# A change to a kernel

A Trainium2 kernel in raw Bass. Each change is traced through the code before it is run; then its result is given, and at the end why.

## The inputs

From the reference program:

~~~python
kernel_name = 'mk_adaln_ffn_d2_seqx_r8_3b3c16'
~~~

The reference program's inputs, by name, type and shape:

~~~text
x: float32 [32, 32, 256]
itok_B_0_7: int32 [32]
L0_cond_weights: float32 [8, 32, 32]
L0_ffn_Wr: float32 [8, 256]
L0_ffn_Wg: float32 [8, 176, 256]
L0_ffn_Wu: float32 [8, 176, 256]
L0_ffn_Wd: float32 [8, 256, 176]
L1_cond_Wg: float32 [256, 1024]
L1_cond_Wu: float32 [256, 1024]
L1_cond_Wd: float32 [1024, 256]
L1_cond_Ag: float32 [8, 256, 16]
L1_cond_Bg: float32 [8, 16, 1024]
L1_cond_Au: float32 [8, 256, 16]
L1_cond_Bu: float32 [8, 16, 1024]
L1_cond_Ad: float32 [8, 1024, 16]
L1_cond_Bd: float32 [8, 16, 256]
L1_ffn_router_w: float32 [16, 256]
L1_ffn_w_gate: float32 [16, 256, 176]
L1_ffn_w_up: float32 [16, 256, 176]
L1_ffn_w_down: float32 [16, 176, 256]
L1_ffn_sh_gate: float32 [256, 704]
L1_ffn_sh_up: float32 [256, 704]
L1_ffn_sh_down: float32 [704, 256]
L1_ffn_sh_gate_w: float32 [256, 1]
~~~

## The kernel

This version passes the check below. Parts that the changes do not touch are left out, as marked.

~~~python
from contextlib import ExitStack
import numpy as np
import concourse.bass as bass
from concourse import mybir
F32 = mybir.dt.float32
F32R = mybir.dt.float32r
BF16 = mybir.dt.bfloat16
I32 = mybir.dt.int32
U32 = mybir.dt.uint32
ALU = mybir.AluOpType
ACT = mybir.ActivationFunctionType
AX_X = mybir.AxisListType.X
P = 128
H = 256
KH = H // P
B, S = 32, 32
N = B * S
NT = N // P
HALF = N // 2
BG = P // S
SUBJ = 8
RANK = 16
I_EXP = 176
E0, K0 = 8, 2
CAP = max(1, int(1.25 * (N * 2 / E0)))
E1, K1 = 16, 4
I_SH = 704
LOGIT1 = E1 + 2
I_COND = 1024
L0, COND, SH = 0, 1, 2
STAGES = (L0, COND, SH)
NC = {L0: E0 * I_EXP // P, COND: I_COND // P, SH: -(-I_SH // P)}
C0 = {st: sum(NC[o] for o in STAGES if o < st) for st in STAGES}
SLOT_TILES = N * K1 // P + E1 - 1
RING = 4
XG = 16
AHEAD = XG + 2
HALF_I = I_EXP // 2
GU_N = 2 * I_EXP
SLOT_COLS = SLOT_TILES + SLOT_TILES % 2
ROUTE_N = 2 * SLOT_COLS
NA = 4
OH_HALF = K1 // 2
ON_PE = 5
LATE = (2, 3, 0, 1)
KIN = {st: KH + (st == COND) for st in STAGES}
MOUT = {st: KH + (st == COND) for st in STAGES}
WIDTH = {st: (2 * KIN[st] + MOUT[st]) * P for st in STAGES}
WMAX = max(WIDTH.values())
SH_TAIL = I_SH - (NC[SH] - 1) * P
assert 2 * SH_TAIL == P
SM_A = 0
SM_BD = SM_A + KH * 2 * P
SM_SPLIT = SM_BD + H
SM_R0 = 0
SM_R1 = SM_R0 + KH * E0
R_N = SM_R1 + KH * LOGIT1
WD_CUT = -(-K1 * NT * (SLOT_COLS + ROUTE_N) // (4 * H))
WD_EXPERTS = ((WD_CUT, E1), (0, WD_CUT))
X_TOK_AT = 6 * 2 * H
CS_ID, CS_TRI, CS_N = 0, P, 2 * P
CB_F, CB_HI, CB_LO, CB_N = 0, E0, 2 * E0, 3 * E0
SPREAD = 2
CI_IOTA, CI_BLK, CI_AD = 0, E1, E1 + BG
CI_N = CI_AD + 4
CT_LT, CT_THR = 0, E1 * E1
CT_ROW = CT_THR + NT
CT_TILE = CT_ROW + P
CT_TOK = CT_TILE + SLOT_COLS
CT_DUMP = CT_TOK + NT * K1
CT_P1 = CT_DUMP + SLOT_TILES
CT_N = CT_P1 + 1
W1_PIECES = NC[COND]
W1_EXP = E1 // W1_PIECES
SPLIT_EXP = 2
W1_SPLITS = E1 // SPLIT_EXP
GU1_FIRST = W1_SPLITS // 2
GU1_LAST = 2
def build(nc, d):
    with ExitStack() as ctx:
        def sb(name, shape, dt=F32):
            return ctx.enter_context(nc.sbuf_tensor(name, shape, dt))
        def sem(name):
            return ctx.enter_context(nc.semaphore(name))
# ... lines 85 to 90 left out
        cst1 = sb("cst1", [P, CT_N])
        def sb_under(name, shape, dt):
            with nc.sbuf_tensor(name, shape, dt) as store:
                return store
# ... lines 95 to 103 left out
        w1_dn = sb("w1_dn", [P, E1 * 2 * H])
        def carve(store, sizes):
            at, parts_of = 0, []
            for n in sizes:
                parts_of.append(store[:, at:at + n])
                at += n
            return parts_of
# ... lines 111 to 146 left out
        r_gate, r_top, r_idx = (v.rearrange("p (t e) -> p t e", t=NT) for v in carve(r_choose, [NT * E1, NT * 8, NT * 8]))
# ... lines 148 to 160 left out
        first = sb("first", [P, E1])
        slot = sb("slot", [P, NT, E1])
        slot_k = sb("slot_k", [P, K1, NT])
        slot_i = sb("slot_i", [P, K1, NT], I32)
        place_i = sb("place_i", [P, 2, K1, NT], I32)
        place = sb("place", [P, 2, K1, NT], BF16)
        row_e = sb("row_e", [P, P, NT], BF16)
        tile_e = sb("tile_e", [P, SLOT_COLS, NT], BF16)
        planes = sb("planes", [P, K1, NT], BF16)
        got = sb("got", [P, SLOT_TILES])
        own_f = sb("own_f", [1, SLOT_TILES])
        own = sb("own", [1, SLOT_TILES], I32)
        empty = sb("empty", [P, SLOT_TILES])
        choice = sb("choice", [P, SLOT_TILES], I32)
        y_row = sb("y_row", [P, SLOT_TILES])
        get_i = sb("get_i", [P, SLOT_TILES], I32)
        get = sb("get", [P, SLOT_TILES], I32)
        put = sb("put", [P, SLOT_TILES], U32)
        w_raw = [sb(f"w_raw{i}", [P, WMAX]) for i in range(2)]
        w_hi = [sb(f"w_hi{i}", [P, WMAX], F32R) for i in range(2)]
        w_lo = [sb(f"w_lo{i}", [P, WMAX], F32R) for i in range(2)]
        silu = [sb(f"silu{i}", [P, HALF]) for i in range(2)]
        hid = [sb(f"hid{i}", [P, HALF]) for i in range(2)]
        hid_parts = sb_under("hid_parts", [P, 4 * HALF], F32)
        hid_hi = [sb(f"hid_hi{i}", [P, HALF], F32R) for i in range(2)]
        hid_lo = [sb(f"hid_lo{i}", [P, HALF], F32R) for i in range(2)]
        oh_row = oh_row_store.rearrange("p (r k t) -> p r k t", k=K1, t=NT)
        oh_tile, oh_val = carve(oh_val_store, [K1 * NT * SLOT_COLS, K1 * NT * ROUTE_N])
        oh_tile = oh_tile.rearrange("p (c k t) -> p c k t", k=K1, t=NT)
        oh_val = oh_val.rearrange("p (j c k t) -> p j c k t", j=2, k=K1, t=NT)
        wide = slice(WIDTH[SH], WIDTH[SH] + H)
        xg = carve(sb("xg", [P, 2 * H]), [H] * 2) + [w[i][:, wide] for w in (w_raw, w_hi, w_lo) for i in range(2)]
        xg += [wsel[:].rearrange("p t d -> p (t d)"), wsub[:].rearrange("p s d -> p (s d)"), r_cmp[:].rearrange("p e f -> p (e f)")]
        xg += carve(r_oh[:].rearrange("p k t e -> p (k t e)"), [H] * 2) + [r_lg_ex[:, 0:H], r_choose[:]]
        xg = [v.bitcast(F32) for v in xg] + [row_e[:, 0:P // 2].rearrange("p r t -> p (r t)").bitcast(F32)]
        xgT_f = sb_under("xgT_f", [P, 4 * H], F32)
        xgT = sb("xgT", [P, 4 * H], F32R)
        xgT_hi, xgT_lo = (carve(xgT[:, i * 2 * H:(i + 1) * 2 * H], [H] * 2) for i in range(2))
        t_silu = [silu[i][:, 0:I_EXP] for i in range(2)]
        t_hid = [hid[i][:, 0:I_EXP] for i in range(2)]
        t_hidT = [sb(f"t_hidT{i}", [HALF_I, 2, P]) for i in range(2)]
        t_out = [w_raw[i][:, q * H:(q + 1) * H] for i, q in ((0, 1), (1, 0), (1, 1), (0, 0))]
        def base(t, n=1):
            s, b, at = t // (NT // 2), t % (NT // 2) // 2, t % 2 * H
            return xT[:, b, s * HALF + at:s * HALF + at + n * H]
# ... lines 206 to 211 left out
        def bank(name):
            return ctx.enter_context(nc.psum_tensor(name, [P, 512], F32))
        Y = [[bank(f"y{m}{s}") for s in range(2)] for m in range(KH)]
        GU = [[bank(f"gu{s}{j}") for j in range(2)] for s in range(2)]
        HA = GU[1]
# ... lines 217 to 223 left out
        out_ps = [Y[0][i][:, 0:H] for i in range(2)]
        s_in = {k: sem("in_" + k) for k in ("cst", "idx", "small", "wsub", "xtok0", "xtok1", "xT", "cst0", "cst1", "routers", "idx_t", "sel")}
        s_raw = [sem(f"raw_landed{i}") for i in range(2)]
        s_comb = [sem(f"comb_landed{i}") for i in range(2)]
        s_scr = sem("scratch_written")
        s_w1 = [sem(f"w1_split_landed{k}") for k in range(W1_PIECES)]
        s_w1d, s_gu1h, s_gu1l = sem("w1_down_landed"), sem("w1_hi1_ready"), sem("w1_lo1_ready")
        s_w1h, s_w1l = sem("w1_hi_ready"), sem("w1_lo_ready")
        s_x2t, s_x2c, s_x2 = sem("x2_turned"), sem("x2_in_sbuf"), sem("x2_in_dram")
        s_ohs, s_slot, s_ids = sem("slot_onehots"), sem("slots_done"), sem("ids_ready")
        s_sgp, s_sgb = sem("sg_spread"), sem("sg_spread_in_sbuf")
        s_bt, s_bc = sem("base_turned"), sem("base_in_sbuf")
        t_get = sem("get_ready")
        t_in = [sem(f"tile_landed{i}") for i in range(XG)]
        t_xT = sem("tile_turned")
        t_xh, t_xl = sem("tile_turned_hi"), sem("tile_turned_lo")
        t_gu, t_act, t_hd = sem("tile_gate_up"), sem("tile_silu"), sem("tile_hid")
        t_hT, t_hTs = sem("tile_hid_turned"), sem("tile_hid_sbuf")
        t_dn, t_put = sem("tile_down"), sem("tile_out_ready")
        s_y = [sem(f"choice_rows_written{j}") for j in range(RING)]
        s_fin, s_fadd = [sem(f"choices_landed{t}") for t in range(NT)], [sem(f"choices_added{t}") for t in range(NT)]
        s_out = sem("out_written")
        s_whi, s_whd = sem("w_hi_ready"), sem("w_hi_down_ready")
        s_wg, s_w = sem("w_gate_up_split"), sem("w_split")
        s_small = sem("small_split")
# ... lines 249 to 268 left out
        def diag(t, k):
            at = ((t - ON_PE) * K1 + k) * P
            return diags[:, at:at + P]
        def half(s):
            return slice(s * HALF, (s + 1) * HALF)
        def comb_rows(c):
            first, last = c * P // I_EXP, ((c + 1) * P - 1) // I_EXP
            cut = P // 2 if first == last else last * I_EXP - c * P
            return ((first, 0, cut), (last, cut, P))
        def pair(st, n, s):
            return GU[s if st == L0 or isinstance(n, int) and n == 2 * C0[COND] + 1 else 0]
        def run_tiles(step):
            for i in range(SLOT_TILES):
                step(i, i % RING)
        def gu_cols(st):
            return slice(0, 2 * KIN[st] * P)
        def split_cols(q):
            return slice(q * SPLIT_EXP * GU_N, (q + 1) * SPLIT_EXP * GU_N)
        def last_cols(q):
            n = (W1_SPLITS - GU1_FIRST) * SPLIT_EXP * GU_N // GU1_LAST
            return slice(E1 * GU_N - (GU1_LAST - q) * n, E1 * GU_N - (GU1_LAST - q - 1) * n)
        def dn_cols(st):
            return slice(2 * KIN[st] * P, WIDTH[st])
        def select_subject(eng, t):
            dim = [P, t.stop - t.start, S, SUBJ]
            return eng.tensor_tensor(wsel8[:, t], wsub[:].rearrange("p s d -> p d s").unsqueeze(1).broadcast_to(dim),
                                     subj_oh[:, t].unsqueeze(2).broadcast_to(dim), ALU.mult)
        tail_cols = slice(0, KH * P)
        late_ps = [[GU[0][1], GU[1][1]], [GU[0][0], GU[1][0]], [GU[0][0]] * 2, [GU[1][0]] * 2]
        def rows(tail):
            return slice(SH_TAIL if tail else 0, P)
        def tile(i):
            return bass.ds(i, 1)
        def isa(i, lo):
            return not isinstance(i, int) or i >= lo
        def below(i, hi):
            return not isinstance(i, int) or i < hi
        def run_chunks(st, first, last, chunk):
            for c in range(first, last):
                chunk(C0[st] + c, (C0[st] + c) % 2)
        def wait_pos(eng, s, v):
            if not isinstance(v, int) or v > 0:
                eng.wait_ge(s, v)
        @block.sync
        def _(sp):
# ... lines 314 to 318 left out
            def raw(st, c, par):
                wait_pos(sp, s_w, c - 1)
                sp.dma_start(w_raw[par][:, 0:WIDTH[st]], d["w"][st][bass.ds(c - C0[st], 1)]
                             .rearrange("a p n -> (a p) n")).then_inc(s_raw[par], 16)
            def raw_first(st):
                for c in range(C0[st], C0[st] + 2):
                    raw(st, c, c % 2)
            def combs(st, c, par):
                wait_pos(sp, s_h, 2 * c - 2)
                for e, a, b in comb_rows(c):
                    sp.dma_start(comb_b[par][a:b], d["scr"][e:e + 1, :].unsqueeze(1).broadcast_to([1, b - a, N])
                                 ).then_inc(s_comb[par], 16)
# ... lines 331 to 339 left out
            sp.wait_ge(s_cmbF, 2)
            sp.dma_start(d["scr"], combT[0:E0, :]).then_inc(s_scr, 16)
            sp.wait_ge(s_scr, 16)
            def l0_chunk(c, par):
                combs(L0, c, par)
                raw(L0, c + 2, par)
            for c in range(2, NC[L0] - 2):
                l0_chunk(c, c % 2)
            for c in range(NC[L0] - 2, NC[L0]):
                combs(L0, c, c % 2)
            sp.dma_start(cst1[:], d["cst1"]).then_inc(s_in["cst1"], 16)
            raw_first(COND)
            sp.wait_ge(s_h, 2 * NC[L0])
            def w1_piece(k):
                n = W1_EXP * GU_N
                sp.dma_start(w1_raw[:, k * n:(k + 1) * n], d["w1_gu"][:, k * n:(k + 1) * n]).then_inc(s_w1[k], 16)
                at = E1 * GU_N + k * n
                sp.dma_start(w1_raw1[:, k * n:(k + 1) * n], d["w1_gu"][:, at:at + n]).then_inc(s_w1[k], 16)
            def cond_chunk(c, par):
                raw(COND, c, par)
                w1_piece(c - C0[COND])
# ... lines 361 to 367 left out
            sp.wait_ge(s_x2c, 4)
            sp.dma_start(d["x2"].rearrange("(t p) h -> p t h", p=P), x_tok[:]).then_inc(s_x2, 16)
            raw(SH, C0[SH] + 4, C0[SH] % 2)
            sp.wait_ge(s_bd, 2)
            sp.wait_ge(s_x2, 16)
            def w1_dn_piece(k):
                w = slice(*(e * 2 * H for e in WD_EXPERTS[k]))
                sp.dma_start(w1_dn[0:HALF_I, w], d["w1_dn"][:, w]).then_inc(s_w1d, 16)
# ... lines 376 to 380 left out
            for w in (tail_cols, dn_cols(SH)):
                sp.dma_start(w_raw[par][:, w], d["w"][SH][c - C0[SH], :, w]).then_inc(s_raw[par], 16)
            for j in range(RING):
                sp.wait_ge(s_y[j], 16 * len(range(j, SLOT_TILES, RING)))
            for t in range(NT):
                sp.dma_start(y_in[t], d["y_k"][0:N * K1].rearrange("(n k) h -> n k h", k=K1)[t * P:(t + 1) * P]
# ... lines 387 to 392 left out
        def _(pool):
            pool.wait_ge(s_in["wsub"], 16)
            pool.wait_ge(s_soh, 1)
            select_subject(nc.gpsimd, slice(NT // 2, NT)).then_inc(s_ws8, 1)
            def low(st, c, par):
                for rounded, split, w in ((s_whi, s_wg, gu_cols(st)), (s_whd, s_w, dn_cols(st))):
                    pool.wait_ge(rounded, c + 1)
                    nc.gpsimd.tensor_tensor(w_lo[par][:, w], w_raw[par][:, w], w_hi[par][:, w].bitcast(F32),
                                            ALU.subtract).then_inc(split, 1)
            low(L0, 0, 0)
            low(L0, 1, 1)
            pool.wait_ge(s_in["small"], 16)
            nc.gpsimd.tensor_copy(small_hi[:], small).then_inc(s_small, 1)
            pool.wait_ge(s_small, 1)
            nc.gpsimd.tensor_tensor(small_lo[:], small, small_hi[:].bitcast(F32),
                                    ALU.subtract).then_inc(s_small, 1)
            run_chunks(L0, 2, NC[L0], lambda c, par: low(L0, c, par))
            def w1_low(q):
                pool.wait_ge(s_w1h, q + 1)
                w = split_cols(q)
                nc.gpsimd.tensor_tensor(w1_lo[:, w], w1_raw[:, w], w1_hi[:, w].bitcast(F32),
                                        ALU.subtract).then_inc(s_w1l, 1)
            def gu1_low(q):
                pool.wait_ge(s_gu1h, q + 1)
                w = split_cols(q)
                nc.gpsimd.tensor_tensor(w1_lo1[:, w], w1_raw1[:, w], w1_hi1[:, w].bitcast(F32),
                                        ALU.subtract).then_inc(s_gu1l, 1)
            for k in range(NC[COND]):
                low(COND, C0[COND] + k, (C0[COND] + k) % 2)
                if k:
                    w1_low(k - 1)
                if 1 <= k <= GU1_FIRST:
                    gu1_low(k - 1)
            low(SH, C0[SH], C0[SH] % 2)
            w1_low(NC[COND] - 1)
            for k in range(1, 3):
                low(SH, C0[SH] + k, (C0[SH] + k) % 2)
            def gather(i, j):
                if i >= XG:
                    pool.wait_ge(t_xT, i - XG + 1)
                nc.gpsimd.indirect_dma_start(xg[j], None, d["x2"], bass.IndirectOffsetOnAxis(ap=get[:, i:i + 1], axis=0)
                                             ).then_inc(t_in[j], 16)
            def scatter(i, j):
                pool.wait_ge(t_put, i + 1)
                nc.gpsimd.indirect_dma_start(d["y_k"], bass.IndirectOffsetOnAxis(ap=put[:, i:i + 1], axis=0), t_out[j], None
                                             ).then_inc(s_y[j], 16)
            def step(i, j):
                scatter(i, j)
                if i < SLOT_TILES - AHEAD:
                    gather(i + AHEAD, (i + AHEAD) % XG)
            pool.wait_ge(s_x2, 16)
            pool.wait_ge(t_get, 1)
            for i in range(AHEAD):
                gather(i, i % XG)
            for i in range(SLOT_TILES):
                step(i, i % RING)
        @block.scalar
        def _(act):
            A = nc.scalar
            def round_gate_up(st, c, par):
                act.wait_ge(s_raw[par], 8 * (c - par) + 16)
                wait_pos(act, s_d if st == COND else s_u, 2 * c - 2)
                w = gu_cols(st)
                A.activation(w_hi[par][:, w], w_raw[par][:, w], ACT.Copy).then_inc(s_whi, 1)
            def round_down(st, c, par):
                wait_pos(act, s_d, 2 * c - 2)
                w = dn_cols(st)
                A.activation(w_hi[par][:, w], w_raw[par][:, w], ACT.Copy).then_inc(s_whd, 1)
            def round_weights(st, c, par):
                round_gate_up(st, c, par)
                round_down(st, c, par)
            def silu_of(st, n, s, tail=False):
                act.wait_ge(*((s_u, n + 1) if tail else (s_g, n + 1)))
                wait_pos(act, s_prod, n - 1)
                gate = pair(st, n, s)[s if tail else 0][0:SH_TAIL if tail else P]
                A.activation(silu[s][rows(tail)], gate, ACT.Silu).then_inc(s_silu, 1)
            def hid_high(st, n, s, tail=False):
                if st == L0:
                    act.wait_ge(s_h, n + 1)
                else:
                    act.wait_ge(s_prod, n + 1)
                wait_pos(act, s_d, n - 1)
                A.activation(hid_hi[s][rows(tail)], hid[s][rows(tail)], ACT.Copy).then_inc(s_hh, 1)
            def chunk_of(st, nxt=None):
                def chunk(c, par):
                    for s in range(2):
                        silu_of(st, 2 * c + s, s)
                        hid_high(st, 2 * c + s, s)
                        if s == (nxt == COND):
                            round_weights(st if nxt is None else nxt, c + 1, 1 - par)
                return chunk
            def units(st, first):
                run_chunks(st, first, NC[st] - 1, chunk_of(st))
                c = C0[st] + NC[st] - 1
                chunk_of(st, st + 1)(c, c % 2)
# ... lines 488 to 497 left out
            act.wait_ge(s_rlg, 1)
            A.activation(r_ex[:, :, 0:E0], r_lg[:, :, 0:E0], ACT.Exp).then_inc(s_exp, 1)
            for n in range(4):
                silu_of(L0, n, n % 2)
                if n == 1:
                    for s in range(2):
                        act.wait_ge(s_cmbS, s + 1)
                        A.activation(combT[0:E0, half(s)], combT_ps[s][0:E0, :], ACT.Copy).then_inc(s_cmbF, 1)
                if n == 2:
                    round_gate_up(L0, 2, 0)
# ... lines 508 to 523 left out
            def w1_high(q):
                act.wait_ge(s_w1[q], 32)
                w = split_cols(q)
                A.activation(w1_hi[:, w], w1_raw[:, w], ACT.Copy).then_inc(s_w1h, 1)
            def gu1_high(w):
                A.activation(w1_hi1[:, w], w1_raw1[:, w], ACT.Copy).then_inc(s_gu1h, 1)
# ... lines 530 to 543 left out
            def turned(b):
                act.wait_ge(s_x2t, b + 1)
                A.activation(x_tok[:, 2 * b:2 * b + 2].rearrange("p t h -> p (t h)"), turn_ps[:],
                             ACT.Copy).then_inc(s_x2c, 1)
            def turned_in(i, par):
                act.wait_ge(t_xT, i + 1)
                if isa(i, 2):
                    act.wait_ge(t_gu, i - 1)
                A.activation(xgT_hi[par], xgT_ps[par], ACT.Copy).then_inc(t_xh, 1)
            def shared(k, s, behind_silu=None):
                silu_of(SH, 2 * (c + k) + s, s)
                if behind_silu:
                    behind_silu()
                hid_high(SH, 2 * (c + k) + s, s)
            def gate_spread(s):
                act.wait_ge(s_sgp, s + 1)
                A.activation(sg_b[:, half(s)], turn_ps[:], ACT.Copy).then_inc(s_sgb, 1)
            def sized(f, k):
                f(SH, c + k, (c + k) % 2)
# ... lines 563 to 585 left out
            def step(i, j):
                par = j % 2
                act.wait_ge(t_gu, i + 1)
                if isa(i, 2):
                    act.wait_ge(t_hd, i - 1)
                A.activation(t_silu[par], gu_ps[par][:, 0:I_EXP], ACT.Silu).then_inc(t_act, 1)
                if below(i, SLOT_TILES - 1):
                    turned_in(i + 1, 1 - par)
                if isinstance(i, int) and 1 <= i < 3:
                    act.wait_ge(s_bt, i)
                    for b in range(2):
                        t = (i - 1) * NT // 2 + 2 * b
                        A.activation(base(t, 2), Y[b][i - 1][:],
                                     ACT.Copy).then_inc(s_bc, 1)
                if isinstance(i, int) and i == 2:
                    par = (c + 5) % 2
                    act.wait_ge(s_raw[par], 8 * (c + 5 - par) + 32)
                    act.wait_ge(s_u, 2 * (c + NA))
                    A.activation(w_hi[par][:, tail_cols], w_raw[par][:, tail_cols], ACT.Copy).then_inc(s_whi, 1)
            run_tiles(step)
            act.wait_ge(t_hd, SLOT_TILES)
# ... lines 607 to 619 left out
        def _(dve):
            count = [0]
            def chain(ins):
                count[0] += 1
                ins.then_inc(s_chain, 1)
                dve.wait_ge(s_chain, count[0])
            V = nc.vector
# ... lines 627 to 630 left out
            V.tensor_tensor(subj_oh[:], cst0[:, CI_IOTA:CI_IOTA + SUBJ].unsqueeze(1).broadcast_to([P, NT, SUBJ]),
                            idx_t[:].unsqueeze(2).broadcast_to([P, NT, SUBJ]), ALU.is_equal).then_inc(s_soh, 1)
            dve.wait_ge(s_soh, 1)
            dve.wait_ge(s_in["wsub"], 16)
            for q in range(4):
# ... lines 636 to 642 left out
                V.tensor_tensor(wblk[:, t], wsel[:, t].unsqueeze(2).broadcast_to(dim),
                                blkm.unsqueeze(1).unsqueeze(3).broadcast_to(dim), ALU.mult).then_inc(s_blk, 1)
            dve.wait_ge(s_in["idx"], 16)
            chain(V.tensor_copy(idx_f[:], idx_i[:]))
            V.tensor_scalar(lmask[:], idx_f[:], cst0[:, CI_AD:CI_AD + 1], None, ALU.is_equal).then_inc(s_cb16, 1)
            dve.wait_ge(s_in["cst"], 16)
            V.tensor_copy(tri[:], cst[:, CS_TRI:CS_TRI + P]).then_inc(s_cb16, 1)
# ... lines 650 to 652 left out
            def act_low(base, src):
                for s in range(2):
                    for m in range(KH):
                        dve.wait_ge(s_acth, base + s * KH + m + 1)
                        V.tensor_tensor(act_lo[:, m, half(s)], src(m, s), act_hi[:, m, half(s)].bitcast(F32),
                                        ALU.subtract).then_inc(s_actl, 1)
            def shift(lg, ne):
                chain(V.reduce_max(r_max[:], lg, axis=AX_X))
                return V.tensor_tensor(r_lg[:, :, 0:ne], lg, r_max[:].unsqueeze(2).broadcast_to([P, NT, ne]),
                                       ALU.subtract)
            def softmax(ne, j):
                dve.wait_ge(s_exp, j)
                chain(V.reduce_sum(r_sum[:], r_ex[:, :, 0:ne], axis=AX_X))
                chain(V.reciprocal(r_rec[:], r_sum[:]))
                chain(V.tensor_tensor(r_gate[:, :, 0:ne], r_ex[:, :, 0:ne],
                                      r_rec[:].unsqueeze(2).broadcast_to([P, NT, ne]), ALU.mult))
# ... lines 669 to 678 left out
            def onehot(out, ne, k):
                iota = cst0[:, CI_IOTA:CI_IOTA + ne].unsqueeze(1).broadcast_to([P, NT, ne])
                return V.tensor_tensor(out[:, k, :, 0:ne], iota,
                                       r_idf[:, :, k].unsqueeze(2).broadcast_to([P, NT, ne]), ALU.is_equal)
            def comb_out():
                for s in range(2):
                    dve.wait_ge(s_cmbT, s + 1)
                    V.tensor_copy(combT_r[0:CB_N, half(s)], combT_ps[s][0:CB_N, :]).then_inc(s_cmbS, 1)
            def product(st, n, s, out, tail=False):
                dve.wait_ge(s_u, n + 1)
                dve.wait_ge(s_silu, n + 1)
                up = pair(st, n, s)[s if tail else 1]
                V.tensor_tensor(out[rows(tail)], silu[s][rows(tail)], up[rows(tail)], ALU.mult).then_inc(s_prod, 1)
            def weigh(st, c, par, s, src):
                dve.wait_ge(s_prod, 2 * c + s + 1)
                if isinstance(c, int) and c < SPREAD:
                    dve.wait_ge(s_sprS, 2 * c + s + 1)
                else:
                    dve.wait_ge(s_comb[par], 16 * (c - par))
                V.tensor_tensor(hid[s][:], src[:], comb_b[par][:, half(s)], ALU.mult).then_inc(s_h, 1)
            def hid_low(n, s, tail=False):
                dve.wait_ge(s_hh, n + 1)
                wait_pos(dve, s_d, n - 1)
                V.tensor_tensor(hid_lo[s][rows(tail)], hid[s][rows(tail)], hid_hi[s][rows(tail)].bitcast(F32),
                                ALU.subtract).then_inc(s_hl, 1)
            def unit(st, c, par, s, tail=False):
                n = 2 * c + s
                product(st, n, s, prod[s] if st == L0 else hid[s], tail)
                if st == L0:
                    weigh(st, c, par, s, prod[s])
                hid_low(n, s, tail)
            def units(st, first):
                run_chunks(st, first, NC[st], lambda c, par: [unit(st, c, par, s) for s in range(2)])
            act_low(0, lambda m, s: act_f[:, m, half(s)])
            dve.wait_ge(s_logit, 1)
            shift(logit_ps[:, 0:NT * E0].rearrange("p (t e) -> p t e", t=NT), E0).then_inc(s_rlg, 1)
            softmax(E0, 1)
            top(E0)
            onehot(r_ohb, E0, 0)
            onehot(r_ohb, E0, 1).then_inc(s_oh, 1)
            product(L0, 0, 0, prod[0])
            dve.wait_ge(s_oh, 1)
# ... lines 721 to 749 left out
            for s in range(2):
                dve.wait_ge(s_d, 2 * C0[COND] - 1 + s)
                for m in range(KH):
                    V.tensor_tensor(xT[:, m, half(s)], xT[:, m, half(s)], Y[m][s][:], ALU.add).then_inc(s_x1, 1)
                for m in range(KH):
                    dve.wait_ge(s_acth, 4 + s * KH + m + 1)
# ... lines 756 to 758 left out
            def keep_adapter(j, s, ps):
                mask = lmask[:, s * B // 2:(s + 1) * B // 2].unsqueeze(2).broadcast_to([P, B // 2, S])
                V.tensor_tensor(la[:, j, half(s)].rearrange("p (b t) -> p b t", t=S),
                                ps[:].rearrange("p (b t) -> p b t", t=S), mask, ALU.mult).then_inc(s_lam, 1)
            def lora_low(j, s, done):
                dve.wait_ge(s_lah, done)
                V.tensor_tensor(la_lo[:, j, half(s)], la[:, j, half(s)], la_hi[:, j, half(s)].bitcast(F32),
                                ALU.subtract).then_inc(s_lal, 1)
# ... lines 767 to 772 left out
            for s in range(2):
                unit(COND, C0[COND], C0[COND] % 2, s)
            dve.wait_ge(s_in["cst1"], 16)
            V.tensor_copy(row_e[:], cst1[:, CT_ROW:CT_ROW + P].unsqueeze(2).broadcast_to([P, P, NT])).then_inc(s_ct, 1)
            V.tensor_copy(tile_e[:], cst1[:, CT_TILE:CT_TILE + SLOT_COLS].unsqueeze(2).broadcast_to([P, SLOT_COLS, NT])
                          ).then_inc(s_ct, 1)
            V.tensor_copy(planes[:].rearrange("p k t -> p (k t)"), cst1[:, CT_TOK:CT_TOK + NT * K1]).then_inc(s_ct, 1)
            units(COND, 1)
            for s in range(2):
# ... lines 782 to 793 left out
            def shared_prod(k, s):
                product(SH, 2 * (c + k) + s, s, hid[s])
            def shared_low(k, s):
                hid_low(2 * (c + k) + s, s)
            def weights_low(k, w, rounded, split):
                par = (c + k) % 2
                dve.wait_ge(rounded, c + k + 1)
                dve.wait_ge(split, c + k)
                V.tensor_tensor(w_lo[par][:, w], w_raw[par][:, w], w_hi[par][:, w].bitcast(F32),
                                ALU.subtract).then_inc(split, 1)
            def gate_up_low(k):
                weights_low(k, gu_cols(SH), s_whi, s_wg)
            def down_low(k):
                weights_low(k, dn_cols(SH), s_whd, s_w)
# ... lines 808 to 820 left out
            chain(V.tensor_tensor(r_kept[:, 0:2], r_oh[:, 0:2], r_oh[:, 2:4], ALU.add))
            V.tensor_tensor(multi[:], r_kept[:, 0], r_kept[:, 1], ALU.add).then_inc(s_oh, 1)
            peak = r_top[:, :, 0:1]
            V.tensor_tensor(r_lg[:, :, 0:E1], r_logit[:, :, 0:E1], peak.broadcast_to([P, NT, E1]), ALU.subtract)
# ... lines 825 to 851 left out
            def slot_rows(h):
                ks, dim = slice(h * OH_HALF, (h + 1) * OH_HALF), [P, P, OH_HALF, NT]
                V.tensor_tensor(oh_row[:, :, ks], row_e[:].unsqueeze(2).broadcast_to(dim),
                                place[:, 0, ks].unsqueeze(1).broadcast_to(dim), ALU.is_equal)
            def slot_values(h):
                ks, dim = slice(h * OH_HALF, (h + 1) * OH_HALF), [P, SLOT_COLS, OH_HALF, NT]
                chain(V.tensor_tensor(oh_tile[:, :, ks], tile_e[:].unsqueeze(2).broadcast_to(dim),
                                      place[:, 1, ks].unsqueeze(1).broadcast_to(dim), ALU.is_equal))
                V.tensor_scalar(oh_val[:, 0, :, ks], oh_tile[:, :, ks], cst1[:, CT_P1:CT_P1 + 1], None, ALU.mult)
                V.tensor_tensor(oh_val[:, 1, :, ks], oh_tile[:, :, ks], planes[:, ks].unsqueeze(1).broadcast_to(dim),
                                ALU.mult).then_inc(s_ohs, 1)
            dve.wait_ge(s_ct, 3)
            dve.wait_ge(s_x2t, 4)
# ... lines 865 to 871 left out
            V.tensor_scalar(r_max[:], r_ex[:, :, E1], 1.0, None, ALU.add)
            chain(V.reduce_sum(r_sum[:], r_ex[:, :, 0:E1], axis=AX_X))
            V.reciprocal(sg[:], r_max[:]).then_inc(s_cmb, 1)
            chain(V.reciprocal(r_rec[:], r_sum[:]))
            chain(V.tensor_tensor(r_w[:], r_ex[:, :, E1 + 1:], r_rec[:].unsqueeze(2).broadcast_to([P, NT, K1]), ALU.mult))
            chain(V.reduce_sum(r_sum[:], r_w[:], axis=AX_X))
            chain(V.tensor_scalar(r_sum[:], r_sum[:], 1e-9, None, ALU.max))
            chain(V.reciprocal(r_rec[:], r_sum[:]))
            chain(V.tensor_tensor(r_w[:], r_w[:], r_rec[:].unsqueeze(2).broadcast_to([P, NT, K1]), ALU.mult))
            shared_prod(1, 1)
            dve.wait_ge(s_slot, 2)
            chain(V.reduce_sum(got[:], slot_ps.rearrange("p (j c) -> p c j", j=2)[:, 0:SLOT_TILES], axis=AX_X))
            chain(V.tensor_scalar(get_i[:], got[:], -1.0, 0.0, ALU.add, ALU.max))
            V.tensor_scalar(get[:], get_i[:], N - 1, None, ALU.bitwise_and).then_inc(t_get, 1)
            shared_low(1, 1)
            chain(V.scalar_tensor_tensor(out=empty[:], in0=got[:], scalar=0.0, in1=cst1[:, CT_DUMP:CT_DUMP + SLOT_TILES],
                                         op0=ALU.is_equal, op1=ALU.mult))
            chain(V.tensor_scalar(choice[:], get_i[:], N.bit_length() - 1, None, ALU.arith_shift_right))
            chain(V.scalar_tensor_tensor(out=y_row[:], in0=get[:], scalar=float(K1), in1=choice[:], op0=ALU.mult, op1=ALU.add))
            V.tensor_tensor(put[:], y_row[:], empty[:], ALU.add)
            gate_up_low(3)
            dim = [1, SLOT_TILES, E1]
            V.tensor_tensor(own_cmp, cst1[0:1, CT_TILE:CT_TILE + SLOT_TILES].unsqueeze(2).broadcast_to(dim),
                            upto[0:1, :].unsqueeze(1).broadcast_to(dim), ALU.is_ge).then_inc(s_own, 1)
            shared_prod(2, 0)
            dve.wait_ge(s_own, 1)
            chain(V.reduce_sum(own_f[:], own_cmp, axis=AX_X))
            V.tensor_scalar(own[:], own_f[:], float(E1 - 1), None, ALU.min).then_inc(s_ids, 1)
            shared_low(2, 0)
            down_low(3)
            shared_prod(2, 1)
            shared_low(2, 1)
            gate_up_low(4)
            def gu1_last_low(q):
                dve.wait_ge(s_gu1h, GU1_FIRST + q + 1)
                w = last_cols(q)
                V.tensor_tensor(w1_lo1[:, w], w1_raw1[:, w], w1_hi1[:, w].bitcast(F32), ALU.subtract).then_inc(s_gu1l, 1)
# ... lines 909 to 913 left out
            def turned_low(i, par):
                dve.wait_ge(t_xh, i + 1)
                V.tensor_tensor(xgT_lo[par], xgT_ps[par], xgT_hi[par].bitcast(F32), ALU.subtract).then_inc(t_xl, 1)
# ... lines 917 to 919 left out
            def gate_shared(s):
                dve.wait_ge(s_sgb, 2)
                dve.wait_ge(s_d, 2 * (C0[SH] + NA) - 1 + s)
                for m in range(KH):
                    V.tensor_tensor(gated[s][m], Y[m][s][:], sg_b[:, half(s)], ALU.mult).then_inc(s_gated, 1)
            def add_x1(s):
                dve.wait_ge(s_gated, KH * (s + 1))
                for m in range(KH):
                    V.tensor_tensor(xT[:, m, half(s)], xT[:, m, half(s)], gated[s][m], ALU.add).then_inc(s_res, 1)
            gate_shared(0)
            def hidden(i, par):
                dve.wait_ge(t_act, i + 1)
                if isa(i, 2):
                    dve.wait_ge(t_hT, i - 1)
                V.tensor_tensor(t_hid[par], t_silu[par], gu_ps[par][:, I_EXP:GU_N], ALU.mult).then_inc(t_hd, 1)
            def output(i, j):
                dve.wait_ge(t_dn, i + 1)
                if isa(i, RING):
                    dve.wait_ge(s_y[j], 4 * (i - j))
                V.tensor_copy(t_out[j], out_ps[j % 2]).then_inc(t_put, 1)
            def turned_hidden(i, par):
                dve.wait_ge(t_hT, SLOT_TILES if not below(i, SLOT_TILES - 2) else i + 1)
                if isa(i, 2):
                    dve.wait_ge(t_dn, i - 1)
                V.tensor_copy(t_hidT[par][:].rearrange("p k n -> p (k n)"), hidT_ps[par]).then_inc(t_hTs, 1)
            def step(i, j):
                hidden(i, j % 2)
                if below(i, SLOT_TILES - 1):
                    turned_low(i + 1, 1 - j % 2)
                if isinstance(i, int) and i < 2:
                    add_x1(i)
                    if i == 0:
                        gate_shared(1)
                if isa(i, 1):
                    turned_hidden(i - 1, 1 - j % 2)
                if isa(i, 2):
                    output(i - 2, (j - 2) % RING)
                if isinstance(i, int) and i == 2:
                    weights_low(5, tail_cols, s_whi, s_wg)
# ... lines 959 to 963 left out
            def late_product(u):
                n, tail = 2 * (c + NA) + LATE.index(u), u >= 2
                dve.wait_ge(s_u, n + 1)
                dve.wait_ge(s_silu, n + 1)
                up = late_ps[u][1]
                V.tensor_tensor(late_hid[u][rows(tail)], late_silu[u][rows(tail)], up[rows(tail)], ALU.mult).then_inc(s_prod, 1)
            def add_choice(t, k):
                if k:
                    dve.wait_ge(s_fadd[t], k)
                else:
                    dve.wait_ge(s_fin[t], 16)
                V.scalar_tensor_tensor(out=base(t), in0=y_in[t][:, k], scalar=r_w[:, t, k:k + 1], in1=base(t),
                                       op0=ALU.mult, op1=ALU.add).then_inc(s_fadd[t], 1)
            def add_choices(t0, t1):
                for k in range(K1):
                    for t in range(t0, t1):
                        add_choice(t, k)
            def add_shared(t):
                s, q = t // (NT // 2), t % (NT // 2)
                dve.wait_ge(s_d, 2 * (c + NC[SH]) - 1 + s)
                if t < ON_PE:
                    dve.wait_ge(s_fadd[t], K1)
                V.scalar_tensor_tensor(out=base(t), in0=Y[q // 2][s][:, (q % 2) * H:(q % 2 + 1) * H], scalar=sg[:, t:t + 1],
                                       in1=base(t), op0=ALU.mult, op1=ALU.add).then_inc(s_fadd[t], 1)
            dve.wait_ge(t_hT, SLOT_TILES)
            def add_sum(t):
                dve.wait_ge(s_ysum, t - ON_PE + 1)
                dve.wait_ge(s_fadd[t], 1)
                V.tensor_tensor(base(t), base(t), sum_ps[t - ON_PE][:, 0:H], ALU.add).then_inc(s_fadd[t], 1)
            for u in LATE:
                late_product(u)
# ... lines 995 to 1002 left out
        def _(pe):
            T = nc.tensor
            def mm3(out, w, x, start, stop):
                T.matmul(out, w[0], x[0], start=start, stop=False)
                T.matmul(out, w[0], x[1], start=False, stop=False)
                return T.matmul(out, w[1], x[0], start=False, stop=stop)
            def parts(t, *ix):
                return tuple(a[ix] for a in t)
            ACTV, SMALL, LA = (act_hi, act_lo), (small_hi, small_lo), (la_hi, la_lo)
            A = slice(None)
# ... lines 1013 to 1020 left out
            def logits(ps, done, off, ne):
                pe.wait_ge(s_in["routers"], 16)
                for t in range(NT):
                    if t % 4 == 0:
                        pe.wait_ge(s_actf, done + (t // 4 + 1) * KH)
                    for k in range(KH):
                        last = T.matmul(ps[:, t * ne:(t + 1) * ne], act_f[:, k, t * P:(t + 1) * P],
                                        routers[:, off + k * ne:off + (k + 1) * ne], start=k == 0, stop=k == KH - 1)
                last.then_inc(s_logit, 1)
            eye = cst[:, CS_ID:CS_ID + P]
            def comb_transposed():
                pe.wait_ge(s_cmb, 1)
                for t in range(NT):
                    ins = T.transpose(combT_ps[t // 4][0:CB_N, (t % 4) * P:(t % 4 + 1) * P], comb[:, t], eye)
                    if t % 4 == 3:
                        ins.then_inc(s_cmbT, 1)
            def comb_spread():
                pe.wait_ge(s_sel, 1)
                for c in range(SPREAD):
                    for s in range(2):
                        pe.wait_ge(s_cmbS, s + 1)
                        if c == 1:
                            pe.wait_ge(s_cmbF, s + 1)
                        T.matmul(Y[c][s][:], sel[0:CB_N, c * P:(c + 1) * P], combT_r[0:CB_N, half(s)], start=True,
                                 stop=True).then_inc(s_sprd, 1)
            def ranks():
# ... lines 1047 to 1054 left out
                last.then_inc(s_rank, 1)
            def gate_up(st, c, par, s, lora=False, between=None, tail=False):
                n, K = 2 * c + s, KIN[st]
                back = 2 if st == L0 or tail and s == 1 else 1
# ... lines 1059 to 1070 left out
                for j, done in ((0, s_g), (1, s_u)):
# ... lines 1072 to 1082 left out
                    last.then_inc(done, 1)
            def down(st, c, par, s, start=False, stop=False, tail=False):
                n = 2 * c + s
                if s == 0:
# ... lines 1087 to 1100 left out
            def middle(st, c, par, start=False, stop=False):
                gate_up(st, c, par, 0)
                down(st, c - 1, 1 - par, 1, start=start)
                gate_up(st, c, par, 1)
                down(st, c, par, 0, stop=stop)
# ... lines 1106 to 1168 left out
            def spread_gate(s):
                pe.wait_ge(s_cmb, 2)
                pe.wait_ge(s_x2c, 4)
                if s:
                    pe.wait_ge(s_sgb, 1)
                for t in range(NT // 2):
                    q = s * NT // 2 + t
                    last = T.matmul(turn_ps[:, t * P:(t + 1) * P], sg[:, q:q + 1].broadcast_to([P, P]), eye, start=True, stop=True)
                last.then_inc(s_sgp, 1)
            def slots(h):
                pe.wait_ge(s_ohs, h + 1)
                for k in range(h * OH_HALF, (h + 1) * OH_HALF):
                    for t in range(NT):
                        last = T.matmul(slot_ps, oh_row[:, :, k, t], oh_val[:, :, :, k, t], start=k == 0 and t == 0,
                                        stop=k == K1 - 1 and t == NT - 1)
                last.then_inc(s_slot, 1)
            def turn_x2(b):
                if b:
                    pe.wait_ge(s_x2c, b)
                for t in range(2 * b, 2 * b + 2):
                    for m in range(KH):
                        last = T.transpose(turn_ps[:, (t % 2) * H + m * P:(t % 2) * H + (m + 1) * P],
                                           act_f[:, m, t * P:(t + 1) * P], eye)
                last.then_inc(s_x2t, 1)
            def turn_in(i, j):
                par = j % 2
                pe.wait_ge(t_in[j], 16 // XG * (i - j) + 16)
                if isa(i, 2):
                    pe.wait_ge(t_xh, i - 1)
                    pe.wait_ge(t_xl, i - 1)
                for k in range(KH):
                    last = T.transpose(xgT_ps[par][:, k * P:(k + 1) * P], xg[j][:, k * P:(k + 1) * P], eye)
                last.then_inc(t_xT, 1)
            c = C0[SH]
            def shared_gu(k, s, between=None):
                gate_up(SH, c + k, (c + k) % 2, s, between=between)
            def shared_dn(k, s):
                down(SH, c + k, (c + k) % 2, s, start=k == 0, stop=k == NA - 1)
# ... lines 1207 to 1247 left out
            def turn_hidden(i, par):
                pe.wait_ge(t_hd, i + 1)
                if isa(i, 2):
                    pe.wait_ge(t_hTs, i - 1)
                for k in range(2):
                    last = T.transpose(hidT_ps[par][:, k * P:(k + 1) * P], t_hid[par][:, k * HALF_I:(k + 1) * HALF_I], eye)
                last.then_inc(t_hT, 1)
            def tile_down(i, par, e):
                pe.wait_ge(t_hTs, i + 1)
                if isa(i, 2):
                    pe.wait_ge(t_put, i - 1)
                for k in range(2):
                    last = T.matmul(out_ps[par], t_hidT[par][:, k], w1_dn[0:HALF_I, bass.ds((e * 2 + k) * H, H)],
                                    start=k == 0, stop=k == 1)
                last.then_inc(t_dn, 1)
            def expert(i):
                return pe.value_load(own[0:1, tile(i)], min_val=0, max_val=E1 - 1)
            def turn_base(s):
                pe.wait_ge(s_res, KH * (s + 1))
                for t in range(4):
                    for m in range(KH):
                        last = T.transpose(Y[t // 2][s][:, (t % 2) * H + m * P:(t % 2) * H + (m + 1) * P],
                                           xT[:, m, (4 * s + t) * P:(4 * s + t + 1) * P], eye)
                last.then_inc(s_bt, 1)
            def step(i, j, e, first=False, more=True):
                par = j % 2
                if not first:
                    tile_gate_up(i, par, e[2])
                if more:
                    e = e + [expert(i + 1)]
                if not first and below(i, SLOT_TILES - 1):
                    turn_in(i + 1, (j + 1) % XG)
                if isinstance(i, int) and 1 <= i < 3:
                    turn_base(i - 1)
                if isa(i, 2):
                    if isinstance(i, int) and i == 2:
                        pe.wait_ge(s_w1d, 16 * len(WD_EXPERTS))
                    if isinstance(i, int) and i < 4:
                        pe.wait_ge(s_bc, KH * (i - 1))
                    tile_down(i - 2, par, e[0])
                if isa(i, 1):
                    turn_hidden(i - 1, 1 - par)
                return e[1:]
# ... lines 1291 to 1316 left out
            def late_tail(s):
                k5 = c + NA + 1
                pe.wait_ge(s_wg, k5 + 1)
                for k in range(KH):
                    ins = mm3(late_ps[2 + s][0][:], parts((w_hi[k5 % 2], w_lo[k5 % 2]), A, slice(k * P, (k + 1) * P)),
                              parts(ACTV, A, k, half(s)), k == 0, k == KH - 1)
                ins.then_inc(s_u, 1)
            def late_down(q, s, tail):
                par, u = (c + q) % 2, 2 * (q - NA) + s
                pe.wait_ge(s_prod, 2 * (c + NA) + LATE.index(u) + 1)
                for t in range(NT // 2):
                    ins = T.matmul(Y[t // 2][s][:, (t % 2) * H:(t % 2 + 1) * H],
                                   late_hid[u][rows(tail), t * P:(t + 1) * P], w_raw[par][rows(tail), dn_cols(SH)],
                                   start=tail and t % 2 == 0, stop=not tail and t % 2 == 1)
                ins.then_inc(s_d, 1)
# ... lines 1332 to 1347 left out
def chunks(gate, up, down):
    k, i = gate.shape
    n = i // P
    def cols(w):
        return w.reshape(k // P, P, n, P).transpose(2, 1, 0, 3).reshape(n, P, k)
    return np.ascontiguousarray(np.concatenate([cols(gate), cols(up), down.reshape(n, P, -1)], axis=2))
def on_partitions(w):
    return w.reshape(KH, P, -1).transpose(1, 0, 2)
def kernel(**inputs):
# ... lines 1357 to 1386 left out
    cst[:, CS_TRI:CS_TRI + P] = np.triu(np.ones((P, P)))
    cst0 = np.zeros((P, CI_N), np.float32)
    cst0[:, CI_IOTA:CI_IOTA + E1] = np.arange(E1)
    cst0[np.arange(P), CI_BLK + np.arange(P) // S] = 1
    cst0[:, CI_AD] = np.arange(P) // RANK
    cst1 = np.zeros((P, CT_N), np.float32)
    cst1[:, CT_LT:CT_LT + E1 * E1] = np.tril(np.ones((E1, E1)), -1).reshape(-1)
    cst1[:, CT_THR:CT_THR + NT] = P * np.arange(NT)
    cst1[:, CT_ROW:CT_ROW + P] = np.arange(P)
    cst1[:, CT_TILE:CT_TILE + SLOT_COLS] = np.arange(SLOT_COLS)
    cst1[:, CT_TOK:CT_TOK + NT * K1] = P * np.arange(NT * K1)
    cst1[:, CT_P1] = np.arange(P) + 1
    cst1[:, CT_DUMP:CT_DUMP + SLOT_TILES] = N * K1 + np.arange(P)[:, None] + P * (np.arange(SLOT_TILES) % RING)
    sel = np.zeros((CB_N, SPREAD * P), np.float32)
    for r in range(SPREAD * P):
        sel[[CB_HI + r // I_EXP, CB_LO + r // I_EXP], r] = 1
    arrays = {
        "sel": sel, "cst0": cst0, "cst1": cst1, "w1_gu": w1_gu, "w1_dn": w1_dn, "cst": cst, "idx": a["itok_B_0_7"].reshape(1, B),
        "idx_t": np.repeat(a["itok_B_0_7"].reshape(NT, BG), S, axis=1).T, "small": small, "routers": routers,
        "wsub": np.tile(a["L0_cond_weights"].transpose(1, 0, 2), (BG, 1, 1)),
        "x_tok": x.reshape(NT, P, H).transpose(1, 0, 2), "xT": on_partitions(x.T), "w0": w0, "wc": wc,
        "ws": ws,
    }
    arrays = {k: np.ascontiguousarray(v) for k, v in arrays.items()}
    nc = bacc.Bacc("TRN2", target_bir_lowering=False, num_devices=1, dynamic_dma_scratch_size=4096)
    d = {k: nc.dram_tensor("in_" + k, v.shape, mybir.dt.from_np(v.dtype), kind="ExternalInput").ap()
         for k, v in arrays.items()}
    d["w"] = {L0: d["w0"], COND: d["wc"], SH: d["ws"]}
    d["scr"] = nc.dram_tensor("scr", (E0, N), F32, kind="Internal").ap()
    d["x2"] = nc.dram_tensor("x2", (N, H), F32, kind="Internal").ap()
    d["y_k"] = nc.dram_tensor("y_k", (N * K1 + RING * P, H), F32, kind="Internal").ap()
    d["out"] = nc.dram_tensor("out", (N, H), F32, kind="ExternalOutput").ap()
    build(nc, d)
    r = run(nc, [{"in_" + k: v for k, v in arrays.items()}], core_ids=[0])
    return r.results[0]["out"].reshape(B, S, H)
~~~

## The check

Each version is built for the chip and then run in the instruction-level simulator with its race detector on. The run must end, and the outputs must be finite and agree with the reference within bounds. A version can fail by a data race, a semaphore race, a deadlock, NaN or inf, wrong values, a read of memory that it has not written, or a refusal by the build. The simulator fills memory that was never written with NaN and refuses most reads of bytes that still belong to an earlier tile.

## Change 1, to the kernel above

~~~diff
--- before.py
+++ after.py
@@ -37,6 +37,7 @@
 AHEAD = XG + 2
 HALF_I = I_EXP // 2
 GU_N = 2 * I_EXP
+EMPTY = N * K1
 SLOT_COLS = SLOT_TILES + SLOT_TILES % 2
 ROUTE_N = 2 * SLOT_COLS
 NA = 4
@@ -67,8 +68,7 @@
 CT_ROW = CT_THR + NT
 CT_TILE = CT_ROW + P
 CT_TOK = CT_TILE + SLOT_COLS
-CT_DUMP = CT_TOK + NT * K1
-CT_P1 = CT_DUMP + SLOT_TILES
+CT_P1 = CT_TOK + NT * K1
 CT_N = CT_P1 + 1
 W1_PIECES = NC[COND]
 W1_EXP = E1 // W1_PIECES
@@ -170,9 +170,7 @@
         got = sb("got", [P, SLOT_TILES])
         own_f = sb("own_f", [1, SLOT_TILES])
         own = sb("own", [1, SLOT_TILES], I32)
-        empty = sb("empty", [P, SLOT_TILES])
         choice = sb("choice", [P, SLOT_TILES], I32)
-        y_row = sb("y_row", [P, SLOT_TILES])
         get_i = sb("get_i", [P, SLOT_TILES], I32)
         get = sb("get", [P, SLOT_TILES], I32)
         put = sb("put", [P, SLOT_TILES], U32)
@@ -189,7 +187,8 @@
         oh_tile = oh_tile.rearrange("p (c k t) -> p c k t", k=K1, t=NT)
         oh_val = oh_val.rearrange("p (j c k t) -> p j c k t", j=2, k=K1, t=NT)
         wide = slice(WIDTH[SH], WIDTH[SH] + H)
-        xg = carve(sb("xg", [P, 2 * H]), [H] * 2) + [w[i][:, wide] for w in (w_raw, w_hi, w_lo) for i in range(2)]
+        xg_first = sb("xg", [P, 2 * H])
+        xg = carve(xg_first, [H] * 2) + [w[i][:, wide] for w in (w_raw, w_hi, w_lo) for i in range(2)]
         xg += [wsel[:].rearrange("p t d -> p (t d)"), wsub[:].rearrange("p s d -> p (s d)"), r_cmp[:].rearrange("p e f -> p (e f)")]
         xg += carve(r_oh[:].rearrange("p k t e -> p (k t e)"), [H] * 2) + [r_lg_ex[:, 0:H], r_choose[:]]
         xg = [v.bitcast(F32) for v in xg] + [row_e[:, 0:P // 2].rearrange("p r t -> p (r t)").bitcast(F32)]
@@ -233,7 +232,7 @@
         s_ohs, s_slot, s_ids = sem("slot_onehots"), sem("slots_done"), sem("ids_ready")
         s_sgp, s_sgb = sem("sg_spread"), sem("sg_spread_in_sbuf")
         s_bt, s_bc = sem("base_turned"), sem("base_in_sbuf")
-        t_get = sem("get_ready")
+        t_get, t_clear = sem("get_ready"), sem("first_rows_cleared")
         t_in = [sem(f"tile_landed{i}") for i in range(XG)]
         t_xT = sem("tile_turned")
         t_xh, t_xl = sem("tile_turned_hi"), sem("tile_turned_lo")
@@ -406,6 +405,8 @@
             pool.wait_ge(s_small, 1)
             nc.gpsimd.tensor_tensor(small_lo[:], small, small_hi[:].bitcast(F32),
                                     ALU.subtract).then_inc(s_small, 1)
+            nc.gpsimd.memset(r_gate[:, :, E0:E1], 0.0).then_inc(t_clear, 1)
+            nc.gpsimd.memset(xg_first[:], 0.0).then_inc(t_clear, 1)
             run_chunks(L0, 2, NC[L0], lambda c, par: low(L0, c, par))
             def w1_low(q):
                 pool.wait_ge(s_w1h, q + 1)
@@ -430,18 +431,19 @@
             def gather(i, j):
                 if i >= XG:
                     pool.wait_ge(t_xT, i - XG + 1)
-                nc.gpsimd.indirect_dma_start(xg[j], None, d["x2"], bass.IndirectOffsetOnAxis(ap=get[:, i:i + 1], axis=0)
-                                             ).then_inc(t_in[j], 16)
+                nc.gpsimd.indirect_dma_start(xg[j], None, d["x2"], bass.IndirectOffsetOnAxis(ap=get[:, i:i + 1], axis=0),
+                                             bounds_check=N - 1, oob_is_err=False).then_inc(t_in[j], 16)
             def scatter(i, j):
                 pool.wait_ge(t_put, i + 1)
-                nc.gpsimd.indirect_dma_start(d["y_k"], bass.IndirectOffsetOnAxis(ap=put[:, i:i + 1], axis=0), t_out[j], None
-                                             ).then_inc(s_y[j], 16)
+                nc.gpsimd.indirect_dma_start(d["y_k"], bass.IndirectOffsetOnAxis(ap=put[:, i:i + 1], axis=0), t_out[j], None,
+                                             bounds_check=N * K1 - 1, oob_is_err=False).then_inc(s_y[j], 16)
             def step(i, j):
                 scatter(i, j)
                 if i < SLOT_TILES - AHEAD:
                     gather(i + AHEAD, (i + AHEAD) % XG)
             pool.wait_ge(s_x2, 16)
             pool.wait_ge(t_get, 1)
+            pool.wait_ge(t_clear, 2)
             for i in range(AHEAD):
                 gather(i, i % XG)
             for i in range(SLOT_TILES):
@@ -881,14 +883,11 @@
             shared_prod(1, 1)
             dve.wait_ge(s_slot, 2)
             chain(V.reduce_sum(got[:], slot_ps.rearrange("p (j c) -> p c j", j=2)[:, 0:SLOT_TILES], axis=AX_X))
-            chain(V.tensor_scalar(get_i[:], got[:], -1.0, 0.0, ALU.add, ALU.max))
-            V.tensor_scalar(get[:], get_i[:], N - 1, None, ALU.bitwise_and).then_inc(t_get, 1)
+            chain(V.tensor_scalar(get_i[:], got[:], -1.0, None, ALU.add))
+            V.tensor_scalar(get[:], get_i[:], EMPTY | N - 1, None, ALU.bitwise_and).then_inc(t_get, 1)
             shared_low(1, 1)
-            chain(V.scalar_tensor_tensor(out=empty[:], in0=got[:], scalar=0.0, in1=cst1[:, CT_DUMP:CT_DUMP + SLOT_TILES],
-                                         op0=ALU.is_equal, op1=ALU.mult))
             chain(V.tensor_scalar(choice[:], get_i[:], N.bit_length() - 1, None, ALU.arith_shift_right))
-            chain(V.scalar_tensor_tensor(out=y_row[:], in0=get[:], scalar=float(K1), in1=choice[:], op0=ALU.mult, op1=ALU.add))
-            V.tensor_tensor(put[:], y_row[:], empty[:], ALU.add)
+            V.scalar_tensor_tensor(out=put[:], in0=get[:], scalar=float(K1), in1=choice[:], op0=ALU.mult, op1=ALU.add)
             gate_up_low(3)
             dim = [1, SLOT_TILES, E1]
             V.tensor_tensor(own_cmp, cst1[0:1, CT_TILE:CT_TILE + SLOT_TILES].unsqueeze(2).broadcast_to(dim),
@@ -1396,7 +1395,6 @@
     cst1[:, CT_TILE:CT_TILE + SLOT_COLS] = np.arange(SLOT_COLS)
     cst1[:, CT_TOK:CT_TOK + NT * K1] = P * np.arange(NT * K1)
     cst1[:, CT_P1] = np.arange(P) + 1
-    cst1[:, CT_DUMP:CT_DUMP + SLOT_TILES] = N * K1 + np.arange(P)[:, None] + P * (np.arange(SLOT_TILES) % RING)
     sel = np.zeros((CB_N, SPREAD * P), np.float32)
     for r in range(SPREAD * P):
         sel[[CB_HI + r // I_EXP, CB_LO + r // I_EXP], r] = 1
@@ -1414,7 +1412,7 @@
     d["w"] = {L0: d["w0"], COND: d["wc"], SH: d["ws"]}
     d["scr"] = nc.dram_tensor("scr", (E0, N), F32, kind="Internal").ap()
     d["x2"] = nc.dram_tensor("x2", (N, H), F32, kind="Internal").ap()
-    d["y_k"] = nc.dram_tensor("y_k", (N * K1 + RING * P, H), F32, kind="Internal").ap()
+    d["y_k"] = nc.dram_tensor("y_k", (N * K1, H), F32, kind="Internal").ap()
     d["out"] = nc.dram_tensor("out", (N, H), F32, kind="ExternalOutput").ap()
     build(nc, d)
     r = run(nc, [{"in_" + k: v for k, v in arrays.items()}], core_ids=[0])
~~~

### Trace

1. The diff, in order.
   - `EMPTY = N * K1` is a new host constant. `CT_DUMP` is dropped, so `CT_P1` moves down and `cst1` shrinks by SLOT_TILES columns.
   - SBUF tiles `empty` and `y_row` are dropped. The `xg` store gets the name `xg_first`.
   - Semaphore `t_clear` is new.
   - Pool gets two memsets: `r_gate[:, :, E0:E1]` and `xg_first`, each with one increment.
   - Gather gets `bounds_check=N - 1`, scatter gets `bounds_check=N * K1 - 1`, both with `oob_is_err=False`. Pool gets `pool.wait_ge(t_clear, 2)` before the gathers.
   - On the Vector engine `get_i` loses its clamp at 0, the mask becomes `EMPTY | N - 1`, and `put` is formed directly from `get` and `choice`.
   - The host fill of CT_DUMP goes, and `y_k` loses RING*P rows.

2. Constants. N = 1024, K1 = 4, E1 = 16, so SLOT_TILES = 32 + 15 = 47 and SLOT_COLS = 48. `CT_P1 = CT_TOK + 32` and `CT_N = CT_P1 + 1`. The host array has shape (P, CT_N) and `cst1` the same, so the DMA shapes agree. The other printed users of CT_DUMP are the host fill and the `empty` instruction, both removed. SBUF use falls by a few columns.

3. Are the indices right for a full slot? `got` is p + 1 + 128*(choice*8 + token block), from 1 to 4096. `get_i` = 0..4095. Python parses the mask as 4096 | 1023 = 5119. For 4095, 4095 & 5119 = 1023, the token. `choice` = 4095 >> 10 = 3. `put` = 1023*4 + 3 = 4095, the last row of `y_k`. For 0 all are 0, and for 2050 the token is 2, the choice is 2 and the row is 10. This agrees with the read `(n k) h -> n k h`. All values stay below 2^24, so the fp32 path is exact.

4. What does an empty slot give? The matmul sums zeros, `got` = 0, and `get_i` = -1 is representable in I32. The Trainium skill states that bit-vector mode passes raw bits, so -1 & 5119 = 5119. That exceeds the gather bound 1023, so the row is skipped. `choice` = -1 under the arithmetic shift. `put` = 5119*4 - 1 = 20475, nonnegative and legal for U32, and above 4095, so the scatter row is skipped. The smaller `y_k` is therefore never written out of range.

5. Does `put` lose an ordering? `get_i` is chained before `get` and `choice` read it. `get` is issued before `choice`, and `choice` is chained before `put`, so an instruction of the in-order Vector queue and its completion wait stand between writer and reader. `shared_low(1, 1)` also lies between. The two removed chains guarded only `empty` and `y_row`. The Pool's reads of `put` follow `t_put`, incremented by `output`, later on the Vector queue. This closes.

6. A skipped gather row leaves the old bytes of `xg[j]`. `turn_in` transposes all 128 rows by a matmul with `eye`, so a NaN in one row would spread to others. What does each of the 16 buffers hold at its first use?
   - 0 and 1: `xg_first`, previously written only by a gather, now zero.
   - 2 to 7: columns 768:1024 of `w_raw`, `w_hi`, `w_lo`. WIDTH[COND] = 9*128 = 1152, and COND's `dn_cols` is 768:1152, so DMA, scalar and Pool wrote them for both parities. SH ends at 768, and `t_out` uses only 0:512.
   - 8 and 9: `wsel`, 8*32 = 256, filled in quarters, and `wsub`, fully loaded.
   - 10: `r_cmp`, whose writer is left out.
   - 11 and 12: `r_oh`, 4*8*16 = 512. Choices 0:2 and 2:4 are added whole by a printed line, with 0:2 and 2:4 already holding layer-1 one-hots.
   - 13: `r_lg_ex[:, 0:H]`. `r_ex` is read at E1 and E1+1 onward, K1 wide, thus 21 columns a token block, and the exponent reads the `r_lg` half and writes the `r_ex` half. The exact layout is left out.
   - 14: `r_choose`, 128 + 64 + 64 = 256. The printed softmax call writes `r_gate` only in 0:E0. The new memset fills 8:16 of each block. The top values and indices are eight wide and written by the router step, which is left out.
   - 15: `row_e[:, 0:64]`, 512 bf16 = 256 fp32 words, written by the `s_ct` copies.
   The two memsets cover `xg_first` and the part of `r_gate` that the printed softmax call leaves unwritten.

7. Are the stale bits finite? Indices as fp32 are subnormals. Pairs of `row_e` read as values up to about 63. Weights, one-hots and logits are modest. A gate product over 256 such terms is far from fp32 overflow. Later trips (i >= 16) find rows of an earlier gather or this same finite content. Garbage rows stay in their own output row: `tile_down` takes tokens as stationary columns, and their scatter is skipped. No NaN source follows from the printed lines.

8. Do the memsets race? `xg_first` has no earlier user; its allocation follows `hid_hi` and `hid_lo`, whose 4*HALF columns exactly cover `hid_parts`, so no freed buffer visibly lies there. `xgT_f` is allocated afterwards. The gathers wait for `t_clear` 2, both increments of which come from Pool, so the wait has one meaning. The `r_gate` memset touches words 8:16 of each group of 16, while the Vector softmax writes 0:8. They interleave without a shared byte. In layer 1 the printed code shifts `r_logit` into `r_lg` and forms `r_w` from `r_ex`, without `r_gate`. The top routine and the allocation of `r_choose` are left out.

9. Does the reader see the old data in order? For i = 0 PE waits for `t_in[0]` 16, raised by a gather issued after `t_clear`, `t_get` and `s_x2`. `t_get` follows the Vector writes. For i = 20, the gather waits `t_xT` >= 5, so slot 4 was turned before. For i = 46, slot 14 follows `t_xT` >= 31. The semaphore count per gather is still 16, so `16 // XG * (i - j) + 16` holds: i = 46 gives 32 + 16 = 48, three gathers on slot 14.

10. Is `y_k` fully written before the read? Every token-choice has a slot, giving 4096 distinct rows. Empty rows no longer write. The waits on `s_y[j]` for all 47 scatters are unchanged. Within one scatter only the skipped rows share the index 20475.

11. Operand legality. Pool memsets target SBUF. The scalar operation with `None` as second operand occurs elsewhere in the code. One more semaphore stays inside the 256 on the core, of which some are reserved.

12. Forecast: the riskiest access is the PE's transpose of rows a gather skipped; the two memsets with `pool.wait_ge(t_clear, 2)` and the earlier full writes close it. What remains is the unprinted layout of the router buffers. A pass is expected.

Verdict before the run: it passes the check (chance of passing: 80 in 100).

### Result

The version passed the check. It also gave the right result on a Trainium2 chip.

## Why change 1 passed

A near version produced NaN or inf:

~~~text
NonfiniteError: gu11 has 192 nan elements, 0.5859375%
~~~

From that version to this one:

~~~diff
--- before.py
+++ after.py
@@ -188,5 +188,6 @@
         oh_val = oh_val.rearrange("p (j c k t) -> p j c k t", j=2, k=K1, t=NT)
         wide = slice(WIDTH[SH], WIDTH[SH] + H)
-        xg = carve(sb("xg", [P, 2 * H]), [H] * 2) + [w[i][:, wide] for w in (w_raw, w_hi, w_lo) for i in range(2)]
+        xg_first = sb("xg", [P, 2 * H])
+        xg = carve(xg_first, [H] * 2) + [w[i][:, wide] for w in (w_raw, w_hi, w_lo) for i in range(2)]
         xg += [wsel[:].rearrange("p t d -> p (t d)"), wsub[:].rearrange("p s d -> p (s d)"), r_cmp[:].rearrange("p e f -> p (e f)")]
         xg += carve(r_oh[:].rearrange("p k t e -> p (k t e)"), [H] * 2) + [r_lg_ex[:, 0:H], r_choose[:]]
@@ -232,5 +233,5 @@
         s_sgp, s_sgb = sem("sg_spread"), sem("sg_spread_in_sbuf")
         s_bt, s_bc = sem("base_turned"), sem("base_in_sbuf")
-        t_get = sem("get_ready")
+        t_get, t_clear = sem("get_ready"), sem("first_rows_cleared")
         t_in = [sem(f"tile_landed{i}") for i in range(XG)]
         t_xT = sem("tile_turned")
@@ -405,4 +406,6 @@
             nc.gpsimd.tensor_tensor(small_lo[:], small, small_hi[:].bitcast(F32),
                                     ALU.subtract).then_inc(s_small, 1)
+            nc.gpsimd.memset(r_gate[:, :, E0:E1], 0.0).then_inc(t_clear, 1)
+            nc.gpsimd.memset(xg_first[:], 0.0).then_inc(t_clear, 1)
             run_chunks(L0, 2, NC[L0], lambda c, par: low(L0, c, par))
             def w1_low(q):
@@ -441,4 +444,5 @@
             pool.wait_ge(s_x2, 16)
             pool.wait_ge(t_get, 1)
+            pool.wait_ge(t_clear, 2)
             for i in range(AHEAD):
                 gather(i, i % XG)
~~~

An empty slot now gives `get` = 5119, above `bounds_check=N - 1`, so the gather skips that row and the buffer keeps its old bytes. `turn_in` then transposes all 128 rows through the PE with `eye`, so a NaN left in a skipped row is read too. The change therefore needs every `xg` buffer to hold finite data before its first gather.

By the printed lines, two stores lack that. `xg_first` is written only by gathers. In `r_choose` the printed softmax call fills `r_gate` only in columns 0:E0. The line `nc.gpsimd.memset(xg_first[:], 0.0)` covers the first store and `nc.gpsimd.memset(r_gate[:, :, E0:E1], 0.0)` the second. `pool.wait_ge(t_clear, 2)` places both before the first gather.

The near version differs only by the name `xg_first`, these memsets, the semaphore and the wait, and it stopped with "gu11 has 192 nan elements". `gu11` is the bank `GU[1][1]`; the lines that place `xgT_ps` and `gu_ps` in the banks are left out. The percentage gives 192 / 0.005859375 = 32768 elements, which is 128 x 256, the size of one turned tile, while a gate/up product is 352 columns wide. The count fits the `r_gate` gap: 8 columns in each of 8 blocks are 64 words a row, and three skipped rows give 192. A skipped row of `xg_first` would give 256. This attribution is inferred from the count; the message does not name the store.

The rule comes from the code and the check: a skipped row is not written, and the simulator fills memory that was never written with NaN.

The trace in hindsight. The forecast was right. Step 6 decided it: it listed the 16 buffers, and found `xg_first` and the `r_gate` columns 8:16 as the parts that only the new memsets fill. Steps 3 and 4 recount correctly: 5119 for the gather, 20475 for the scatter, both above their bounds. Step 9's 48 for i = 46 is also right.

Step 6 goes too far where it says that a NaN in one row would spread to others. If each NaN had spread over the 128 rows of its column, the 64 unwritten columns of `r_gate` would have given 8192 NaN elements; the near version reports 192, which fits three rows that kept their NaN to themselves. The need for finite buffers stands without the spread, because the near version was stopped by these NaN elements.

Steps 6 and 8 rested on left-out lines for `r_cmp`, `r_lg_ex`, the top values and the allocation of `r_choose`. The pass settles that these buffers were finite in the simulator, and that the `r_gate` memset met no race it reports. The near version's NaN confirms that bytes which only the memsets fill reach a PSUM bank; it does not show that they reached a gate/up product. The correct result on the chip settles the skipped rows for that run.

To carry over. When an indirect gather starts skipping out-of-range rows, list every buffer of its ring and find who wrote all of its bytes before the first gather, since a transpose by matmul reads the skipped rows too.
